# A change to a kernel

A Trainium2 kernel in raw Bass. Each change is traced through the code before it is run; then its result is given, and at the end why.

## The inputs

From the reference program:

~~~python
kernel_name = 'mk_cond_resid_d4_seqx_r4_f68d38'
~~~

The reference program's inputs, by name, type and shape:

~~~text
x: float32 [32, 256, 256]
itok_Sx32_0_1023: int32 [256, 32]
condB_uprev: float32 [32]
condB_tauraws: float32 [32]
cond_256: float32 [32, 64]
condB_bn2: float32 [32]
cond_1024: float32 [32, 256]
itok_B_0_7: int32 [32]
fside_BxSxS_0: float32 [32, 256, 256]
itok_B_0_5: int32 [32]
mask_SxS_bk0: bool [256, 256]
mask_Sx32_bk1: bool [256, 32]
L0_cond_Wq: float32 [256, 256]
L0_cond_bq: float32 [256]
L0_cond_Wk: float32 [256, 256]
L0_cond_bk: float32 [256]
L0_cond_Wv: float32 [256, 256]
L0_cond_bv: float32 [256]
L0_cond_Wo: float32 [256, 256]
L0_cond_bo: float32 [256]
L1_cond_tau_ctx: float32 []
L1_cond_Wg: float32 [256, 512]
L1_cond_bg: float32 [256]
L1_cond_Wn1: float32 [64, 256]
L1_cond_bn1: float32 [64]
L1_cond_Wsoma: float32 [256, 256]
L1_cond_bsoma: float32 [256]
L1_cond_Wtemp: float32 [256, 256]
L1_cond_btemp: float32 [256]
L1_cond_Wout: float32 [256, 256]
L1_cond_gamma: float32 [256]
L1_cond_beta: float32 [256]
L2_cond_W1: float32 [256, 1024]
L2_cond_b1: float32 [1024]
L2_cond_W2: float32 [1024, 192]
L2_cond_b2: float32 [192]
L2_cond_We: float32 [8, 1024, 64]
L2_cond_be: float32 [8, 64]
L3_cond_braak_embed: float32 [6, 256]
~~~

## The kernel

This version passes the check below. Parts that the changes do not touch are left out, as marked.

~~~python
from contextlib import contextmanager, ExitStack
import concourse.bass as bass
from concourse import mybir
F32 = mybir.dt.float32
F32R = mybir.dt.float32r
BF16 = mybir.dt.bfloat16
I32 = mybir.dt.int32
U8 = mybir.dt.uint8
ALU = mybir.AluOpType
ACT = mybir.ActivationFunctionType
AX = mybir.AxisListType
P = 128
S = 256
D = 256
C = D // P
HEADS, DH = 16, 16
# ... lines 17 to 19 left out
GROUPS = 8
TERMS = 3
E_BUFS = 4
def at_least(eng, sem, value):
    if isinstance(value, int) and value <= 0:
        return
    eng.wait_ge(sem, value)
def landed(n, par):
    return 8 * (n - par) + 16
@contextmanager
def pairs(eng, first, end):
    with eng.Fori(0, (end - first) // 2) as i:
        yield i * 2 + first
def attention_layer(nc, sem_ctx, ctx, t, X, NB, consts):
    def sb(name, shape, dt):
        return ctx.enter_context(nc.sbuf_tensor("a_" + name, shape, dt))
    def ps(name, shape, dt=F32):
        return ctx.enter_context(nc.psum_tensor("a_" + name, shape, dt))
    def sem(name):
        return sem_ctx.enter_context(nc.semaphore("a_" + name))
    ident, ident_bf, iota_bf = consts["ident"], consts["ident_bf"], consts["iota_bf"]
    wq, wk, wv, wo = (sb(n, [P, C, D], F32) for n in ("wq", "wk", "wv", "wo"))
    bias = sb("bias", [P, 4, C], F32)
    bq = sb("bq", [P, C], F32)
# ... lines 44 to 50 stand in the diff
    e = [sb(f"e{i}", [P, 4, S], F32) for i in range(E_BUFS)]
    top = sb("top", [P, C, HEADS], F32)
    max_row = sb("max_row", [HEADS, S], F32R)
    raw_v = [sb(f"raw{half}", [P, C, S], F32) for half in range(2)]
    den, rden = sb("den", [P, 32], F32), sb("rden", [P, 32], F32)
    den_rows, r_rows = (nc.dram_tensor("a_" + n, [4, 2, C * S], F32).ap() for n in ("den_rows", "r_rows"))
    r_rep = sb("r_rep", [P, C, S], F32)
    att = sb("att", [P, C, S], F32)
    u_all = sb("u_all", [P, NB], F32)
# ... lines 60 to 66 stand in the diff
    val_f = sb("val_f", [P, C, K_SPARSE], F32)
    hot = sb("hot", [P, K_SPARSE, S], BF16)
# ... lines 69 to 81 stand in the diff
    bank1 = ps("bank1", [P, C, S])
    d_const, d_idx, d_u, d_mask, d_w, d_b = (sem(n) for n in ("d_const", "d_idx", "d_u", "d_mask", "d_w", "d_b"))
    const_cast, lam_done, g_step, scaled, lam_exp = (sem(n) for n in ("const_cast", "lam", "g_step", "scaled", "lam_exp"))
    hot_done, hot_mm, cnt_done = sem("hot"), sem("hot_mm"), sem("cnt")
    setup_mm, bo_done, setup_done = sem("setup_mm"), sem("bo"), sem("setup_done")
    d_xs, d_x = [sem("d_xs0"), sem("d_xs1")], sem("d_x")
    stack_free = [sem("stack_free0"), sem("stack_free1")]
    proj_q, proj_k, proj_v = sem("proj_q"), sem("proj_k"), sem("proj_v")
    qf_done, kf_done, hi_done, lo_done, v_done = (sem(n) for n in ("qf", "kf", "hi", "lo", "v"))
    d_stack, d_max = [sem("d_stack0"), sem("d_stack1")], sem("d_max")
    s_done, red_done = sem("s_done"), sem("red_done")
    t_done, exp_done, p_done, pv_done = sem("t_done"), sem("exp_done"), sem("p_done"), sem("pv_done")
    mt_done, mrow_done = sem("mt_done"), sem("mrow_done")
# ... lines 95 to 102 stand in the diff
        body(1, 1, True, True, True)
        if NB > 4:
            with pairs(eng, 2, NB - 2) as n:
                body(n, 0, True, True, True)
                body(n + 1, 1, True, True, True)
        body(NB - 2, 0, False, True, True)
        body(NB - 1, 1, False, False, True)
    STACK_DMAS = 2 * TERMS * 2
    CONSTS = ("ident", "iota")
    def members(g):
        half, cc, chunk = g // 4, g // 2 % 2, g % 2
        return half, cc, 2 * half + cc, chunk
    block = ctx.enter_context(nc.Block())
    @block.sync
    def _(sp):
# ... lines 118 to 120 left out
            sp.dma_start(consts[name][:], t[name]).then_inc(d_const, 16)
        sp.dma_start(u_all[:], t["u"].partition_broadcast(P)).then_inc(d_u, 16)
        for i, name in enumerate(("bq", "bk", "bv", "bo")):
            sp.dma_start(bias[:, i], t[name]).then_inc(d_b, 16)
        for w, name in ((wq, "wq"), (wk, "wk"), (wv, "wv"), (wo, "wo")):
# ... lines 126 to 133 stand in the diff
            for done, term, first, step in ((hi_done, 0, 1, 1), (lo_done, 1, 1, 2), (lo_done, 2, 0, 2)):
# ... lines 135 to 141 stand in the diff
            sp.wait_ge(mrow_done, n + 1)
            for r in range(2):
                sp.dma_start(st[par][64 * r + 48:64 * r + 49, 0].bitcast(F32), max_row[8 * r:8 * r + 8].bitcast(F32))\
                  .then_inc(d_max, 16)
        stack(0, 0, 0)
        stack(0, 0, 1)
        stack(1, 1, 0)
        maxima(0, 0)
        def staged(n, par):
            sp.wait_ge(proj_v, n - 1)
            sp.dma_start(xs[par][:], t["xT"][bass.ds(n, 1)].rearrange("o (k p) s -> p (o k) s", p=P)
                         if not isinstance(n, int) else t["xT"][n].rearrange("(k p) s -> p k s", p=P)).then_inc(d_xs[par], 16)
        def body(n, par, stage, proj, maxi):
            if maxi:
                stack(n + 1, 1 - par, 1)
            at_least(sp, d_x, n * 16)
            sp.dma_start(X[:, :, bass.ds(n * S, S)] if not isinstance(n, int) else X[:, :, n * S:n * S + S],
                         t["xT"][bass.ds(n, 1)].rearrange("o (k p) s -> p (o k) s", p=P)
                         if not isinstance(n, int) else t["xT"][n].rearrange("(k p) s -> p k s", p=P)).then_inc(d_x, 16)
            if proj:
# ... lines 162 to 164 left out
            if maxi:
# ... lines 166 to 178 left out
    def _(pool):
        for half in stack_free:
            pool.sem_inc(half, 2)
        for i in range(2):
            for r in range(2):
                pool.memset(st[i][64 * r + 32:64 * r + 64, 1].bitcast(F32), -1.0).then_inc(zero, 1)
            pool.wait_ge(zero, 3 * i + 2)
# ... lines 186 to 220 stand in the diff
            xo = X[:, :, n * S:n * S + S] if isinstance(n, int) else X[:, :, bass.ds(n * S, S)]
            pool.tensor_tensor(xo, delta[:], xo, ALU.add).then_inc(x1_done, 1)
        def denominators(n):
            at_least(pool, d_den, n * 16)
            for half in range(2):
# ... lines 226 to 240 stand in the diff
            pool.dma_start(r_rep[:].rearrange("p c s -> p (c s)"),
                           r_rows.rearrange("j h s -> (j h) s").unsqueeze(1).to_broadcast([8, DH, C * S])).then_inc(d_rep, 16)
# ... lines 243 to 267 stand in the diff
    @block.vector
    def _(dve):
        done = [0]
        def link(ins):
            done[0] += 1
            ins.then_inc(g_step, 1)
            dve.wait_ge(g_step, done[0])
# ... lines 275 to 277 left out
        link(dve.tensor_scalar(idx_f[:], idx_f[:], 1.0, None, ALU.add))
        link(dve.tensor_tensor(idx_f[:], idx_f[:], val_f[:], ALU.mult))
        link(dve.tensor_scalar(idx_f[:], idx_f[:], -1.0, None, ALU.add))
        dve.wait_ge(d_const, 16 * len(CONSTS))
        dve.tensor_copy(ident_bf[:], ident[:]).then_inc(const_cast, 1)
        dve.tensor_copy(iota_bf[:], consts["iota"][:]).then_inc(const_cast, 1)
        dve.wait_ge(const_cast, 2)
        for k in range(C):
            for j in range(K_SPARSE):
                if k:
                    dve.wait_ge(hot_mm, j + 1)
# ... lines 289 to 307 stand in the diff
        link(dve.tensor_scalar(absent[:], cnt[:], 0.0, NEG, ALU.is_equal, ALU.mult))
        dve.wait_ge(setup_mm, 1)
        dve.tensor_tensor(bo_all[:], ps_t[1][:, 0, 0:C], bias[:, 3], ALU.add).then_inc(bo_done, 1)
        dve.wait_ge(setup_mm, 2)
        link(dve.tensor_copy(cnt_t[:], ps_t[0][:]))
        dve.wait_ge(bo_done, 1)
        dve.sem_inc(setup_done, 1)
        def row_max(n, g):
# ... lines 316 to 324 stand in the diff
            if g == 0:
                dve.wait_ge(w_ready, n + 1)
            buf = e[g % E_BUFS]
            dve.scalar_tensor_tensor(out=buf[:], in0=buf[:], scalar=BIG,
                                     in1=w_t[par][:, kc].unsqueeze(1).to_broadcast([P, 4, S]),
                                     op0=ALU.min, op1=ALU.mult).then_inc(p_done, 1)
# ... lines 331 to 334 left out
        def normalize(n):
            dve.wait_ge(d_rep, 16 * (n + 1))
            dve.wait_ge(d_merge, 64 * (n + 1))
            at_least(dve, wo_done, n)
            dve.tensor_tensor(att[:], raw_v[0][:], r_rep[:], ALU.mult).then_inc(att_done, 1)
        def body(n, par, proj, maxi, finish):
            for g in range(GROUPS):
                if maxi:
# ... lines 343 to 351 stand in the diff
            row_max(0, g)
        batches(dve, body)
        reciprocal(NB - 1)
        normalize(NB - 1)
    @block.scalar
    def _(act):
        act.wait_ge(d_u, 16)
        act.activation(lam[:], u_all[:], ACT.Exp, scale=-5.0).then_inc(lam_exp, 1)
        act.wait_ge(d_w, 16 * 4)
        act.wait_ge(d_b, 16 * 4)
        act.activation(wq[:], wq[:], ACT.Copy, scale=0.25).then_inc(scaled, 1)
        act.activation(bq[:], bias[:, 0], ACT.Copy, scale=0.25).then_inc(scaled, 1)
        act.wait_ge(scaled, 2)
        def whole_q(n):
            act.wait_ge(proj_q, n + 1)
            at_least(act, lo_done, n)
            for c in range(C):
                act.activation(full[:, 0, c], bank0[:, c], ACT.Identity, bias=bq[:, c:c + 1]).then_inc(qf_done, 1)
        def whole_k(n):
            act.wait_ge(proj_k, n + 1)
            at_least(act, lo_done, n)
# ... lines 373 to 385 stand in the diff
            for k in range(C):
                ins = act.activation(delta[:, k], bank0[:, k], ACT.Identity, bias=bo_all[:, k:k + 1])
            ins.then_inc(delta_done, 1)
        def values(n, par):
            act.wait_ge(proj_v, n + 1)
            if not (isinstance(n, int) and n < 2):
                act.wait_ge(pv_done, (n - 1) * GROUPS)
            for half in range(2):
                src = bank0[:].rearrange("p k (c h e) -> p (k c) h e", c=C, h=2)[:, :, half].rearrange("p a (j d) -> p a j d", j=4)
                dst = v_pad[par][:].rearrange("p k (c h j) w -> p (k c) h j w", c=C, h=2)[:, :, half, :, 16 * half:16 * half + 16]
                ins = act.activation(dst, src, ACT.Copy)
            ins.then_inc(v_done, 1)
        def exps(n, g):
            if not (isinstance(n, int) and n == 0 and g < E_BUFS):
                act.wait_ge(pv_done, n * GROUPS + g - E_BUFS + 1)
            for r in range(2):
                act.wait_ge(t_done, 2 * (n * GROUPS + g) + r + 1)
                act.activation(e[g % E_BUFS][:, 2 * r:2 * r + 2], ps_t[r][:], ACT.Exp).then_inc(exp_done, 1)
        def max_rows(n):
            act.wait_ge(mt_done, n + 1)
            if not (isinstance(n, int) and n == 0):
                act.wait_ge(d_max, 32 * n)
            act.activation(max_row[:], bank1[0:HEADS, 0], ACT.Copy).then_inc(mrow_done, 1)
        def raw(n, half):
# ... lines 410 to 432 stand in the diff
                    raw(n, 0)
                if g == 7 and finish:
                    projected(n - 1)
            if maxi:
# ... lines 437 to 439 left out
        act.activation(decay[:], lam[:], ACT.Exp, scale=-1.0).then_inc(lam_exp, 1)
        for n in range(2):
            whole_q(n)
            whole_k(n)
# ... lines 444 to 453 stand in the diff
        def project_q(n, par):
            pe.wait_ge(d_xs[par], landed(n, par))
            if isinstance(n, int) and n < 4:
                if n == 2:
# ... lines 458 to 485 left out
        def count(k):
            for j in range(K_SPARSE):
                pe.wait_ge(hot_done, k * K_SPARSE + j + 1)
                pe.matmul(ps_v[0][:, k], ident_bf[:], hot[:, j], start=(j == 0), stop=(j == K_SPARSE - 1)).then_inc(hot_mm, 1)
        def turn_counts():
            pe.wait_ge(cnt_done, 1)
            for qc in range(C):
                for kc in range(C):
                    ins = pe.transpose(ps_t[0][:, kc, qc * P:qc * P + P], cnt[:, qc, kc * P:kc * P + P], ident[:])
            ins.then_inc(setup_mm, 1)
        def score_rows(n, par, g):
            half, cc, j, qc = members(g)
            if g == 0:
# ... lines 499 to 515 stand in the diff
                pe.wait_ge(d_max, 32 * (n + 1))
            if not (isinstance(n, int) and n == 0 and g == 0):
                pe.wait_ge(exp_done, 2 * (n * GROUPS + g))
            for c in range(C):
                for r in range(2):
                    rows = slice(64 * r, 64 * r + 49)
                    ins = pe.matmul(ps_t[r][:, c], st[par][rows, 1, j, c, kc * P:kc * P + P], st[par][rows, 0, j, c],
# ... lines 523 to 525 left out
        def mix_values(n, par, g):
            half, cc, _, kc = members(g)
            pe.wait_ge(p_done, n * GROUPS + g + 1)
            if g == 0:
                pe.wait_ge(v_done, n + 1)
                if not (isinstance(n, int) and n == 0):
                    pe.wait_ge(raw_done, 2 * n - 1)
            if g == 4:
                at_least(pe, raw_done, 2 * n)
            for j in range(4):
                ins = pe.matmul(ps_v[half][32 * j:32 * j + 32, cc], v_pad[par][:, kc, 4 * (2 * cc + half) + j], e[g % E_BUFS][:, j],
                                start=(g % 4 == 0), stop=(g % 4 == 3), tile_position=(0, 32 * j), skip_group_check=True)
                if j == 2 and g % 4 == 1:
# ... lines 539 to 545 stand in the diff
                pe.wait_ge(kf_done, n + 2)
            for qc in range(C):
                ins = pe.transpose(bank1[0:HEADS, 0, qc * P:qc * P + P], top[:, qc], ident[:])
            ins.then_inc(mt_done, 1)
        def project_out(n):
# ... lines 551 to 560 left out
        def body(n, par, proj, maxi, finish):
            for g in range(GROUPS):
                if maxi:
                    score_rows(n + 1, 1 - par, g)
                score_cols(n, par, g)
                if g == 0 and proj:
                    project_q(n + 2, par)
                if g == 1 and proj:
                    project_k(n + 2, par)
                if g == 7 and finish:
                    project_out(n - 1)
                if maxi and g in (4, 5):
# ... lines 573 to 575 left out
            if maxi:
                transpose_max(n + 1)
            mix_values(n, par, GROUPS - 2)
            mix_values(n, par, GROUPS - 1)
# ... lines 580 to 582 left out
        for m in range(C):
            for k in range(C):
                ins = pe.matmul(ps_t[1][:, 0, m:m + 1], wo[:, k, m * P:m * P + P], bias[:, 2, k:k + 1],
# ... lines 586 to 598 left out
        for g in range(GROUPS):
# ... lines 600 to 609 left out
def trace_layer(nc, sem_ctx, ctx, t, X, NB, consts):
    def sb(name, shape, dt=F32):
        return ctx.enter_context(nc.sbuf_tensor("b_" + name, shape, dt))
    def ps(name, shape, dt=F32):
        return ctx.enter_context(nc.psum_tensor("b_" + name, shape, dt))
    def sem(name):
        return sem_ctx.enter_context(nc.semaphore("b_" + name))
# ... lines 617 to 622 left out
    parts = lambda n, shape: (sb(n + "_hi", shape, F32R), sb(n + "_lo", shape, F32R))
    wg_p, wn1_p = parts("wg", [P, 2 * C, D]), parts("wn1", [P, C, HID1])
    wsoma_p, wtemp_p, wout_p = (parts(n, [P, C, D]) for n in ("wsoma", "wtemp", "wout"))
    x_p = [parts(f"x{i}", [P, C, S]) for i in range(2)]
    ctx_p, temp_p, mixed_p = (parts(n, [P, C, S]) for n in ("ctx", "temp", "mixed"))
# ... lines 628 to 677 left out
    pA = ps("pA", [P, C, S])
    pB = ps("pB", [P, 2, S])
    pS = [ps(f"pS{i}", [P, 2, D]) for i in range(2)]
    pL = [ps(f"pL{i}", [P, C, S]) for i in range(2)]
    pY = ps("pY", [P, C, S])
    pZ = ps("pZ", [P, C, S])
    d_tab, w_hi, w_lo, ones_done = sem("d_tab"), sem("w_hi"), sem("w_lo"), sem("ones")
    xhi_done, xlo_done, chi_done, clo_done, temphi_done, templo_done, mixhi_done, mixlo_done = (
        sem(n) for n in ("xhi", "xlo", "chi", "clo", "temphi", "templo", "mixhi", "mixlo"))
    d_in, v_step, a_set, a_bl, pe_set, set_done = (sem(n) for n in ("d_in", "v_step", "a_set", "a_bl", "pe_set", "set_done"))
    ctx_done, wg_done, thg_done, gated_done = (sem(n) for n in ("ctx", "wg", "thg", "gated"))
    h1_done, gelu1_done, mod_done, thm_done, modst_done, vmod = (sem(n) for n in ("h1", "gelu1", "mod", "thm", "modst", "vmod"))
    modt_done, tht_done, modt_ready, dec_done = (sem(n) for n in ("modt", "tht", "modt_ready", "dec"))
    gt_done, gtev_done = sem("gt"), sem("gtev")
    st_done, sw_done, yin_done, yev_done, ytr_done = (sem(n) for n in ("st", "sw", "yin", "yev", "ytr"))
    lag_done, prod_done, inner_done, temp_done = (sem(n) for n in ("lag", "prod", "inner", "temp"))
    soma_mm, soma_done, gate_mm, tho_done, mixed_done = (sem(n) for n in ("soma_mm", "soma", "gate_mm", "tho", "mixed"))
    out_mm, sq_done, var_mm, std_done, rstd_done, normed_done, scaled_done, x2_done = (
        sem(n) for n in ("out_mm", "sq", "var_mm", "std", "rstd", "normed", "scaled", "x2"))
# ... lines 697 to 703 left out
    def rows(w):
# ... lines 705 to 724 left out
    def _(pool):
# ... lines 726 to 728 left out
        for i, (w, (hi, lo)) in enumerate(((wn1, wn1_p), (wg, wg_p), (wsoma, wsoma_p), (wtemp, wtemp_p))):
            pool.tensor_tensor(lo[:], w[:], hi[:].bitcast(F32), ALU.subtract).then_inc(w_lo, 1)
# ... lines 731 to 739 left out
        def residual(n):
            pool.wait_ge(scaled_done, n + 1)
            pool.tensor_tensor(xn(n), scaled[:], xn(n), ALU.add).then_inc(x2_done, 1)
        def low_inputs(n, par):
            pool.wait_ge(xhi_done, n + 1)
            pool.tensor_tensor(x_p[par][1][:], xn(n), x_p[par][0][:].bitcast(F32), ALU.subtract).then_inc(xlo_done, 1)
            pool.wait_ge(chi_done, n + 1)
            pool.tensor_tensor(ctx_p[1][:], ctx_e[:], ctx_p[0][:].bitcast(F32), ALU.subtract).then_inc(clo_done, 1)
# ... lines 748 to 760 left out
    def _(dve):
        done = [0]
        def link(ins):
            done[0] += 1
            ins.then_inc(v_step, 1)
            dve.wait_ge(v_step, done[0])
# ... lines 767 to 813 left out
        dve.sem_inc(set_done, 1)
# ... lines 815 to 821 left out
        def modulation(n, par):
# ... lines 823 to 825 left out
            dve.tensor_scalar(mod_st[par][:], th_m[:], 0.5, 1.0, ALU.mult, ALU.add).then_inc(vmod, 1)
            low = slice(TRACES, 2 * TRACES)
            dve.tensor_scalar(mod_f[low], th_m[low], 0.5, 1.0, ALU.mult, ALU.add).then_inc(vmod, 1)
            dve.wait_ge(vmod, 2 * n + 2)
            dve.tensor_tensor(mod_st[par][low], mod_f[low], mod_st[par][low].bitcast(F32), ALU.subtract).then_inc(modst_done, 1)
# ... lines 831 to 836 left out
        def lag_sum(n, par, lag):
# ... lines 838 to 840 left out
            if lag == 0:
                at_least(dve, temp_done, n)
                dve.tensor_tensor(rows(inner), rows(gated[par]), rows(pL[0]), ALU.mult).then_inc(prod_done, 1)
                return
            pr = rows(prod[lag % 2]).rearrange("p (a j) -> p a j", j=STEP)[:, :, 0:STEP - lag]
            dve.tensor_tensor(pr, g[:, :, 0:STEP - lag], m[:, :, 0:STEP - lag], ALU.mult).then_inc(prod_done, 1)
# ... lines 847 to 850 left out
            dve.tensor_tensor(y, y, pr, ALU.add).then_inc(inner_done, 1)
        def total(n):
# ... lines 853 to 855 left out
            dve.tensor_tensor(temporal[:], inner[:], pY[:], ALU.add).then_inc(temp_done, 1)
        def low_temporal(n):
            dve.wait_ge(temphi_done, n + 1)
            dve.tensor_tensor(temp_p[1][:], temporal[:], temp_p[0][:].bitcast(F32), ALU.subtract).then_inc(templo_done, 1)
        def low_mixed(n):
            dve.wait_ge(mixhi_done, n + 1)
            dve.tensor_tensor(mixed_p[1][:], mixed[:], mixed_p[0][:].bitcast(F32), ALU.subtract).then_inc(mixlo_done, 1)
# ... lines 863 to 868 left out
        def norm(n):
# ... lines 870 to 874 left out
            dve.tensor_tensor(normed[:], pZ[:], rstd[:].unsqueeze(1).to_broadcast([P, C, S]), ALU.mult).then_inc(normed_done, 1)
# ... lines 876 to 911 left out
    def _(act):
# ... lines 913 to 920 left out
        for k in range(C):
            act.activation(blend_t[:, k], blend_t[:, k], ACT.Exp, bias=bl_max[:, k:k + 1]).then_inc(a_bl, 1)
# ... lines 923 to 932 left out
        act.activation(wout_p[0][:], wout[:], ACT.Copy).then_inc(w_hi, 1)
        def high_x(n, par):
            if not (isinstance(n, int) and n < 2):
                act.wait_ge(soma_mm, n - 1)
            act.activation(x_p[par][0][:], xn(n), ACT.Copy).then_inc(xhi_done, 1)
        def high_context(n):
            act.wait_ge(ctx_done, n + 1)
            at_least(act, wg_done, C * n)
            act.activation(ctx_p[0][:], ctx_e[:], ACT.Copy).then_inc(chi_done, 1)
        def high_temporal(n):
            act.wait_ge(temp_done, n + 1)
            at_least(act, gate_mm, n)
            act.activation(temp_p[0][:], temporal[:], ACT.Copy).then_inc(temphi_done, 1)
        def high_mixed(n):
            act.wait_ge(mixed_done, n + 1)
            at_least(act, out_mm, n)
            act.activation(mixed_p[0][:], mixed[:], ACT.Copy).then_inc(mixhi_done, 1)
# ... lines 950 to 955 left out
        def hidden(n):
            act.wait_ge(h1_done, n + 1)
            at_least(act, modt_done, n)
            act.activation(h1[0:HID1], pB[0:HID1, 0], ACT.Gelu, bias=bn1[:]).then_inc(gelu1_done, 1)
        def mod_rows(n):
            act.wait_ge(mod_done, n + 1)
            at_least(act, modst_done, n)
            act.activation(th_m[:], pB[0:3 * TRACES, 1], ACT.Tanh, scale=0.5).then_inc(thm_done, 1)
        def mod_cols(n):
# ... lines 965 to 969 left out
            act.activation(mod_t[:], th_t[:], ACT.Copy, scale=0.5, bias=1.0).then_inc(modt_ready, 1)
        def turned(n, par):
            act.wait_ge(gt_done, n + 1)
            if not (isinstance(n, int) and n < 2):
                act.wait_ge(st_done, (n - 1) * 4)
            act.activation(gated_t[par][:], pA[:], ACT.Copy).then_inc(gtev_done, 1)
        def spread_out(n):
            act.wait_ge(yin_done, 4 * (n + 1))
            at_least(act, ytr_done, n)
            act.activation(outer_t[:], pY[:], ACT.Copy).then_inc(yev_done, 1)
# ... lines 980 to 995 left out
        def deviation(n):
            act.wait_ge(var_mm, n + 1)
            at_least(act, rstd_done, n)
            act.activation(std[:], pB[:, 0], ACT.Sqrt, bias=eps[:]).then_inc(std_done, 1)
# ... lines 1000 to 1049 left out
    def _(pe):
# ... lines 1051 to 1062 left out
        def gate_in(n, par, m):
# ... lines 1064 to 1069 left out
            product(pA[:, m], wg_p, ctx_p, [(C + k, k) for k in range(C)], m, first=False).then_inc(wg_done, 1)
# ... lines 1071 to 1105 left out
        def spread(n, q):
            pe.wait_ge(sw_done, 4 * n + q + 1)
            if q == 0:
                at_least(pe, tho_done, n)
            for i in range(2):
                j = (2 * q + i) % 4
                ins = pe.matmul(pY[32 * j:32 * j + 32, q // 2], spread_w[:], state[q % 2][:, i],
                                start=True, stop=True, tile_position=(0, 32 * j))
            ins.then_inc(yin_done, 1)
# ... lines 1115 to 1207 left out
def expert_and_final(nc, sem_ctx, ctx, t, X, NB, consts):
    def sb(name, shape, dt=F32):
        return ctx.enter_context(nc.sbuf_tensor("c_" + name, shape, dt))
    def ps(name, shape, dt=F32):
        return ctx.enter_context(nc.psum_tensor("c_" + name, shape, dt))
    def sem(name):
        return sem_ctx.enter_context(nc.semaphore("c_" + name))
# ... lines 1215 to 1244 left out
    d_in = sem("d_in")
    d_exp, d_bias, d_emb, d_key, d_val, stored = ([sem(f"{n}{i}") for i in range(2)]
                                                  for n in ("d_exp", "d_bias", "d_emb", "d_key", "d_val", "stored"))
    d_w1, d_b1, d_w2, w_hi, w_lo = (sem(n) for n in ("d_w1", "d_b1", "d_w2", "w_hi", "w_lo"))
    xhi_done, xlo_done, ehi_done, elo_done = (sem(n) for n in ("xhi", "xlo", "ehi", "elo"))
    hid_mm, gelu_done, hhi_done, hlo_done, out_mm, x3_done = (sem(n) for n in ("hid_mm", "gelu", "hhi", "hlo", "out_mm", "x3"))
    query_done, s_mm, max_done, exp_done, inv_done, prob_done = (sem(n) for n in ("query", "s_mm", "max", "exp", "inv", "prob"))
    t_mm, pt_done, v_mm, y_done = (sem(n) for n in ("t_mm", "pt", "v_mm", "y"))
# ... lines 1253 to 1271 left out
    def _(sp):
# ... lines 1273 to 1282 left out
        def load(n, par):
# ... lines 1284 to 1288 left out
            sp.dma_start(we[par][:], t["we"][bass.ds(expert, 1)].rearrange("o p k e -> p (o k) e")).then_inc(d_exp[par], 16)
            if not (isinstance(n, int) and n < 2):
                sp.wait_ge(x3_done, n - 1)
            sp.dma_start(b2[par][SHARED - P:P, 1:2], t["be"][bass.ds(expert, 1)].rearrange("o p f -> p (o f)")).then_inc(d_bias[par], 16)
            if not (isinstance(n, int) and n < 2):
                sp.wait_ge(query_done, n - 1)
            sp.dma_start(embed[par][:], embed_all[:, bass.ds(stage, 1)].rearrange("p o f -> p (o f)")).then_inc(d_emb[par], 16)
# ... lines 1296 to 1311 left out
    def _(pool):
# ... lines 1313 to 1317 left out
        def expert_low(n, par):
            pool.wait_ge(ehi_done, n + 1)
            pool.tensor_tensor(w2b_lo[par][:, :, SHARED - P:P], we[par][:], w2b_hi[par][:, :, SHARED - P:P].bitcast(F32),
                               ALU.subtract).then_inc(elo_done, 1)
# ... lines 1322 to 1329 left out
        for par in range(2):
            pool.wait_ge(stored[par], landed(NB - 2 + par, par))
    @block.vector
    def _(dve):
        def low_x(n, par):
            dve.wait_ge(xhi_done, n + 1)
            at = slice(n * S, n * S + S) if isinstance(n, int) else bass.ds(n * S, S)
            dve.tensor_tensor(x_lo[par][:], X[:, :, at], x_hi[par][:].bitcast(F32), ALU.subtract).then_inc(xlo_done, 1)
        def split(n, r):
# ... lines 1339 to 1343 left out
            dve.tensor_tensor(hid_lo[r][:], hid[r % 2][:], hid_hi[r][:].bitcast(F32), ALU.subtract).then_inc(hlo_done, 1)
        def residual(n, par):
            dve.wait_ge(out_mm, ROUNDS * (n + 1))
            dve.wait_ge(d_bias[par], landed(n, par))
            for k in range(C):
                ins = dve.scalar_tensor_tensor(out=xn(n, k), in0=pO[:, k], scalar=b2[par][:, k:k + 1], in1=xn(n, k),
                                               op0=ALU.add, op1=ALU.add)
            ins.then_inc(x3_done, 1)
        def queries(n, par):
            dve.wait_ge(x3_done, n + 1)
            dve.wait_ge(d_emb[par], landed(n, par))
# ... lines 1355 to 1358 left out
        def maxima(n):
            dve.wait_ge(s_mm, n + 1)
            dve.tensor_reduce(neg_max[:], pS[:], AX.X, ALU.max, negate=True).then_inc(max_done, 1)
        def normalize(n):
# ... lines 1363 to 1366 left out
            for k in range(C):
                dve.tensor_scalar(prob[:, k], prob[:, k], row_inv[:, k:k + 1], None, ALU.mult).then_inc(prob_done, 1)
        def final(n, par):
            dve.wait_ge(v_mm, n + 1)
            if not (isinstance(n, int) and n < 2):
                dve.wait_ge(stored[par], landed(n - 2, par))
            at = slice(n * S, n * S + S) if isinstance(n, int) else bass.ds(n * S, S)
            dve.tensor_tensor(y[par][:], pV[:], X[:, :, at], ALU.add).then_inc(y_done, 1)
# ... lines 1375 to 1394 left out
        dve.tensor_tensor(w1_lo[:], w1[:], w1_hi[:].bitcast(F32), ALU.subtract).then_inc(w_lo, 1)
# ... lines 1396 to 1410 left out
    def _(act):
        def high_x(n, par):
# ... lines 1413 to 1415 left out
            act.activation(x_hi[par][:], X[:, :, at], ACT.Copy).then_inc(xhi_done, 1)
        def expert_high(n, par):
            act.wait_ge(d_exp[par], landed(n, par))
            if not (isinstance(n, int) and n < 2):
                act.wait_ge(out_mm, ROUNDS * (n - 1))
            act.activation(w2b_hi[par][:, :, SHARED - P:P], we[par][:], ACT.Copy).then_inc(ehi_done, 1)
        def hidden(n, r):
# ... lines 1423 to 1425 left out
            for i in range(2):
                ins = act.activation(hid[r % 2][:, i], pH[r][:, i], ACT.Gelu, bias=b1[:, 2 * r + i:2 * r + i + 1])
            ins.then_inc(gelu_done, 1)
        def exps(n):
# ... lines 1430 to 1432 left out
            for k in range(C):
                ins = act.activation(prob[:, k], pS[:, k], ACT.Exp, bias=neg_max[:, k:k + 1], accum_out=row_sum[:, k:k + 1])
            ins.then_inc(exp_done, 1)
        def turned(n):
            act.wait_ge(t_mm, n + 1)
            at_least(act, v_mm, n)
            act.activation(prob_t[:], pT[:], ACT.Copy).then_inc(pt_done, 1)
        def body(n, par, ahead, splits, has_3):
# ... lines 1441 to 1447 left out
            if has_3:
                turned(n - 1)
# ... lines 1450 to 1456 left out
        act.activation(w1_hi[:], w1[:], ACT.Copy).then_inc(w_hi, 1)
        high_x(1, 1)
        act.wait_ge(d_w2, 16)
        act.activation(w2a_hi[:], w2[:, :, 0:P], ACT.Copy)
        for i in range(2):
            ins = act.activation(w2b_hi[i][:, :, 0:SHARED - P], w2[:, :, P:SHARED], ACT.Copy)
# ... lines 1463 to 1469 left out
        turned(NB - 1)
    @block.tensor
    def _(pe):
# ... lines 1473 to 1485 left out
        def output(n, par, r):
# ... lines 1487 to 1490 left out
            for i in range(2):
                m = 2 * r + i
                for half, (hi, lo) in enumerate(((w2a_hi, w2a_lo), (w2b_hi[par], w2b_lo[par]))):
                    for term, (w, h) in enumerate(((hi, hid_hi[r]), (lo, hid_hi[r]), (hi, hid_lo[r]))):
                        ins = pe.matmul(pO[:, half], w[:, m], h[:, i], start=(m == 0 and half == 0 and term == 0),
                                        stop=(m == HC - 1 and half == 1 and term == 2), skip_group_check=True)
            ins.then_inc(out_mm, 1)
        def scores(n, par):
            pe.wait_ge(query_done, n + 1)
            pe.wait_ge(d_key[par], landed(n, par))
# ... lines 1501 to 1512 left out
        def mix_values(n, par):
            pe.wait_ge(pt_done, n + 1)
            pe.wait_ge(d_val[par], landed(n, par))
# ... lines 1516 to 1546 left out
def build_program(nc, t):
    NB = t["xT"].shape[0]
    with ExitStack() as whole:
        X = whole.enter_context(nc.sbuf_tensor("x_all", [P, C, NB * S], F32))
        shapes = {"ident": ([P, P], F32), "iota": ([P, S], F32), "ident_bf": ([P, P], BF16), "iota_bf": ([P, S], BF16)}
        consts = {name: whole.enter_context(nc.sbuf_tensor(name, *shape)) for name, shape in shapes.items()}
        for layer in (attention_layer, trace_layer, expert_and_final):
            with ExitStack() as tiles:
                layer(nc, whole, tiles, t, X, NB, consts)
# ... lines 1556 to 1559 left out
    before = np.concatenate([STEP * np.arange(CHUNKS)[None] - 1 - p[:, None],
                             STEP * np.arange(LATE, CHUNKS)[None] - 1 - P - p[:, None]], 1)
# ... lines 1562 to 1567 left out
def layouts(a):
    import numpy as np
    def turned(w):
        return w.T
    def column(b):
        return b.reshape(-1, P).T
    heads = np.array([8 * (j % 2) + 4 * (j // 2) + 2 * half + cc for cc in range(C) for half in range(2) for j in range(4)])
# ... lines 1575 to 1577 left out
        return slots(w).reshape((C, 2, 4, DH) + w.shape[1:]).swapaxes(1, 2).reshape(w.shape)
    l0, l1, l2 = ({k[8:]: v for k, v in a.items() if k.startswith(p)} for p in ("L0_cond_", "L1_cond_", "L2_cond_"))
    wn2 = np.concatenate([turned(a["cond_256"]), a["condB_bn2"][None]])
    out = {
        "xT": a["x"].transpose(0, 2, 1),
# ... lines 1583 to 1589 stand in the diff
        "bg": column(l1["bg"]), "bn1": l1["bn1"].reshape(-1, 1), "bsoma": column(l1["bsoma"]),
        "btemp": column(l1["btemp"]), "gamma": column(l1["gamma"]), "beta": column(l1["beta"]),
        "tau_c": l1["tau_ctx"].reshape(1), "tau_col": np.tile(a["condB_tauraws"], P // TRACES).reshape(P, 1),
        "tau_row": a["condB_tauraws"], "blend_t": turned(a["cond_1024"]),
        "w1": l2["W1"], "b1": column(l2["b1"]), "w2": l2["W2"], "b2": l2["b2"].reshape(-1, 1),
# ... lines 1595 to 1604 left out
    data = layouts({name: np.asarray(a) for name, a in inputs.items()})
# ... lines 1606 to 1616 left out
~~~

## The check

Each version is built for the chip and then run in the instruction-level simulator with its race detector on. The run must end, and the outputs must be finite and agree with the reference within bounds. A version can fail by a data race, a semaphore race, a deadlock, NaN or inf, wrong values, a read of memory that it has not written, or a refusal by the build. The simulator fills memory that was never written with NaN and refuses most reads of bytes that still belong to an earlier tile.

## Change 1, to the kernel above

~~~diff
--- before.py
+++ after.py
@@ -44,7 +44,7 @@
     bo_all = sb("bo_all", [P, C], F32)
     xs = [sb(f"xs{i}", [P, C, S], F32) for i in range(2)]
     full = sb("full", [P, 2, C, S], F32)
-    split = sb("split", [P, 4, C, S], F32R)
+    split = [sb(f"split{i}", [P, 4, C, S], F32R) for i in range(2)]
     delta = sb("delta", [P, C, S], F32)
     st = [sb(f"st{i}", [P, 2, 4, C, S], F32R) for i in range(2)]
     v_pad = [sb(f"v_pad{i}", [P, C, HEADS, 32], F32) for i in range(2)]
@@ -60,7 +60,7 @@
     lam = sb("lam", [P, NB], F32)
     decay = sb("decay", [P, NB], F32)
     mix = sb("mix", [P, NB, 4], F32)
-    mix_m, mix_w = sb("mix_m", [P, 4], F32), sb("mix_w", [P, 4], F32)
+    mix_n = [sb(f"mix{i}", [P, 4], F32) for i in range(2)]
     idx_i = sb("idx_i", [P, C, K_SPARSE], I32)
     idx_f = sb("idx_f", [P, C, K_SPARSE], F32)
     val_u = sb("val_u", [P, C, K_SPARSE], U8)
@@ -69,13 +69,12 @@
     cnt = sb("cnt", [P, C, S], F32)
     cnt_t = sb("cnt_t", [P, C, S], F32)
     absent = sb("absent", [P, C, S], F32)
-    msk_u = sb("msk_u", [P, 2, C, S], U8)
-    off = sb("off", [P, C, S], F32)
+    msk_u = sb("msk_u", [P, C, S], U8)
     off_t = sb("off_t", [P, C, S], F32)
-    t_off, t_sparse = sb("t_off", [P, C, S], F32), sb("t_sparse", [P, C, S], F32)
+    dense_w, sparse_w = sb("dense_w", [P, C, S], F32), sb("sparse_w", [P, C, S], F32)
     w_t = [sb(f"w_t{i}", [P, C, S], F32) for i in range(2)]
     add_m = [sb(f"add_m{i}", [P, C, S], BF16) for i in range(2)]
-    ps_s = [ps(f"s{r}", [P, C, S]) for r in range(2)]
+    ps_s = ps("s", [P, 2, C, S])
     ps_t = [ps(f"t{r}", [P, C, S]) for r in range(2)]
     ps_v = [ps(f"v{half}", [P, C, S]) for half in range(2)]
     bank0 = ps("bank0", [P, C, S])
@@ -95,8 +94,7 @@
     raw_done, rden_done = sem("raw"), sem("rden")
     d_row, d_den, d_r, d_rep, d_merge = (sem(n) for n in ("d_row", "d_den", "d_r", "d_rep", "d_merge"))
     att_done, wo_done, x1_done, delta_done = (sem(n) for n in ("att", "wo", "x1", "delta"))
-    mix_done, mixm_done, mixw_done, m_step, w_step, w_ready, m_ready = (
-        sem(n) for n in ("mix", "mixm", "mixw", "m_step", "w_step", "w_ready", "m_ready"))
+    mix_done, mixn_done, parts_done, w_ready, m_ready = (sem(n) for n in ("mix", "mixn", "parts", "w_ready", "m_ready"))
     zero, pool_seen = sem("zero"), sem("pool_seen")
     def batches(eng, body):
         body(0, 0, True, True, False)
@@ -126,8 +124,7 @@
             sp.dma_start(w[:], t[name].rearrange("(k p) e -> p k e", p=P)).then_inc(d_w, 16)
         for n in range(2):
             sp.dma_start(xs[n][:], t["xT"][n].rearrange("(k p) s -> p k s", p=P)).then_inc(d_xs[n], 16)
-        sp.dma_start(msk_u[:, 0], t["mask"].rearrange("(k p) s -> p k s", p=P)).then_inc(d_mask, 16)
-        sp.dma_start(msk_u[:, 1], t["maskT"].rearrange("(k p) s -> p k s", p=P)).then_inc(d_mask, 16)
+        sp.dma_start(msk_u[:], t["maskT"].rearrange("(k p) s -> p k s", p=P)).then_inc(d_mask, 16)
         sp.wait_ge(zero, 6)
         def stack(n, par, half):
             sp.wait_ge(stack_free[half], n + 1)
@@ -135,7 +132,7 @@
                 sp.wait_ge(done, n + 1)
                 for r in range(2):
                     for j in (2 * half, 2 * half + 1):
-                        rows = split[64 * r + 16 * j:64 * r + 16 * j + 16, first:first + step + 1:step].bitcast(F32)
+                        rows = split[par][64 * r + 16 * j:64 * r + 16 * j + 16, first:first + step + 1:step].bitcast(F32)
                         sp.dma_start(st[par][64 * r + 16 * term:64 * r + 16 * term + 16, :, j].bitcast(F32), rows)\
                           .then_inc(d_stack[half], 16)
         def maxima(n, par):
@@ -186,35 +183,27 @@
             pool.memset(v_pad[i][:], 1.0).then_inc(zero, 1)
             pool.wait_ge(zero, 3 * i + 3)
         def masks(n, par):
-            pool.tensor_copy(mix_m[:], mix[:, n] if isinstance(n, int) else mix[:, bass.ds(n, 1)].rearrange("p o f -> p (o f)"))\
-                .then_inc(mixm_done, 1)
-            at_least(pool, w_ready, n - 1 if not (isinstance(n, int) and n < 2) else n)
             at_least(pool, m_ready, n)
-            pool.wait_ge(mixm_done, n + 1)
-            pool.tensor_tensor(t_sparse[:], absent[:], mix_m[:, 0:1].unsqueeze(2).to_broadcast([P, C, S]), ALU.mult).then_inc(m_step, 1)
-            pool.tensor_scalar(t_off[:], off[:], mix_m[:, 3:4], None, ALU.mult).then_inc(m_step, 1)
-            pool.wait_ge(m_step, n * 2 + 2)
-            if not (isinstance(n, int) and n < 2):
-                pool.wait_ge(s_done, (n - 1) * 2 * GROUPS)
-            pool.tensor_tensor(add_m[par][:], t_off[:], t_sparse[:], ALU.add).then_inc(m_ready, 1)
+            if not (isinstance(n, int) and n < 2):
+                pool.wait_ge(s_done, (n - 1) * GROUPS)
+                pool.wait_ge(parts_done, n - 1)
+            pool.sem_inc(pool_seen, 1)
+            pool.tensor_copy(mix_n[par][:], mix[:, n] if isinstance(n, int) else mix[:, bass.ds(n, 1)].rearrange("p o f -> p (o f)"))\
+                .then_inc(mixn_done, 1)
+            pool.wait_ge(mixn_done, n + 1)
+            pool.tensor_tensor(add_m[par][:], absent[:], mix_n[par][:, 0:1].unsqueeze(2).to_broadcast([P, C, S]), ALU.mult)\
+                .then_inc(m_ready, 1)
         def weights(n, par):
-            pool.tensor_copy(mix_w[:], mix[:, n] if isinstance(n, int) else mix[:, bass.ds(n, 1)].rearrange("p o f -> p (o f)"))\
-                .then_inc(mixw_done, 1)
-            at_least(pool, w_ready, n)
-            pool.wait_ge(m_ready, NB if isinstance(n, int) and n + 2 > NB else (1 if isinstance(n, int) and n == 0 else n + 2))
-            pool.wait_ge(mixw_done, n + 1)
-            pool.tensor_tensor(t_sparse[:], cnt_t[:], mix_w[:, 0:1].unsqueeze(2).to_broadcast([P, C, S]), ALU.mult).then_inc(w_step, 1)
-            pool.tensor_scalar(t_off[:], off_t[:], mix_w[:, 2:3], mix_w[:, 1:2], ALU.mult, ALU.add).then_inc(w_step, 1)
-            pool.wait_ge(w_step, n * 2 + 2)
+            pool.wait_ge(parts_done, n + 1)
             if not (isinstance(n, int) and n < 2):
                 pool.wait_ge(p_done, (n - 1) * GROUPS)
-            pool.tensor_tensor(w_t[par][:], t_off[:], t_sparse[:], ALU.add).then_inc(w_ready, 1)
-        def low_parts(n):
+            pool.tensor_tensor(w_t[par][:], dense_w[:], sparse_w[:], ALU.add).then_inc(w_ready, 1)
+        def low_parts(n, par):
             pool.wait_ge(hi_done, n + 1)
-            if not (isinstance(n, int) and n == 0):
+            if not (isinstance(n, int) and n < 2):
                 for half in d_stack:
-                    pool.wait_ge(half, n * 16 * STACK_DMAS)
-            pool.tensor_tensor(split[:, 0::3], full[:], split[:, 1:3].bitcast(F32), ALU.subtract).then_inc(lo_done, 1)
+                    pool.wait_ge(half, (n - 1) * 16 * STACK_DMAS)
+            pool.tensor_tensor(split[par][:, 0::3], full[:], split[par][:, 1:3].bitcast(F32), ALU.subtract).then_inc(lo_done, 1)
         def residual(n):
             pool.wait_ge(delta_done, n + 1)
             pool.wait_ge(d_x, 16 * (n + 1))
@@ -226,15 +215,19 @@
                 pool.wait_ge(raw_done, 2 * n + half + 1)
                 pool.sem_inc(pool_seen, 1)
                 pool.dma_start(den_rows[:, half], raw_v[half][16 * (1 - half)::32].rearrange("j c s -> j (c s)")).then_inc(d_row, 16)
+        def compact(n):
             pool.wait_ge(d_row, 32 * (n + 1))
             at_least(pool, rden_done, n)
             pool.sem_inc(pool_seen, 1)
             pool.dma_start(den[:], den_rows.rearrange("j h (m k) -> (j h m) k", k=32)).then_inc(d_den, 16)
-        def spread(n):
+            for j in range(4):
+                pool.dma_start(raw_v[0][32 * j + 16:32 * j + 32], raw_v[1][32 * j + 16:32 * j + 32]).then_inc(d_merge, 16)
+        def reciprocal_rows(n):
             pool.wait_ge(rden_done, n + 1)
             at_least(pool, d_rep, n * 16)
             pool.sem_inc(pool_seen, 1)
             pool.dma_start(r_rows.rearrange("j h (m k) -> (j h m) k", k=32), rden[:]).then_inc(d_r, 16)
+        def spread(n):
             pool.wait_ge(d_r, 16 * (n + 1))
             at_least(pool, att_done, n)
             pool.sem_inc(pool_seen, 1)
@@ -243,25 +236,31 @@
         def body(n, par, proj, maxi, finish):
             if finish:
                 denominators(n - 1)
+            if maxi:
+                weights(n + 1, 1 - par)
+            if not (isinstance(n, int) and n < 2):
+                residual(n - 2)
+            if finish:
+                compact(n - 1)
+            if proj:
+                low_parts(n + 2, par)
+            if finish:
+                reciprocal_rows(n - 1)
+                spread(n - 1)
             if proj:
                 masks(n + 2, par)
-            if finish:
-                spread(n - 1)
-            if maxi:
-                weights(n + 1, 1 - par)
-            if proj:
-                low_parts(n + 2)
-            if finish:
-                residual(n - 1)
-        low_parts(0)
+        low_parts(0, 0)
+        low_parts(1, 1)
         pool.wait_ge(mix_done, 1)
         pool.wait_ge(setup_done, 1)
         masks(0, 0)
-        low_parts(1)
+        masks(1, 1)
         weights(0, 0)
-        masks(1, 1)
         batches(pool, body)
         denominators(NB - 1)
+        compact(NB - 1)
+        residual(NB - 2)
+        reciprocal_rows(NB - 1)
         spread(NB - 1)
         residual(NB - 1)
         pool.wait_ge(x1_done, NB)
@@ -289,19 +288,15 @@
                 dve.tensor_scalar(hot[:, j], iota_bf[:], idx_f[:, k, j:j + 1], None, ALU.is_equal).then_inc(hot_done, 1)
         dve.wait_ge(lam_exp, 1)
         dve.tensor_scalar(lam[:], lam[:], 10.0, None, ALU.mult).then_inc(lam_done, 1)
-        dve.wait_ge(d_mask, 16 * 2)
-        link(dve.tensor_copy(off[:], msk_u[:, 0]))
-        link(dve.tensor_copy(off_t[:], msk_u[:, 1]))
-        link(dve.tensor_scalar(off[:], off[:], -1.0, 1.0, ALU.mult, ALU.add))
+        dve.wait_ge(d_mask, 16)
+        link(dve.tensor_copy(off_t[:], msk_u[:]))
         link(dve.tensor_scalar(off_t[:], off_t[:], -1.0, 1.0, ALU.mult, ALU.add))
         dve.wait_ge(lam_done, 1)
         dve.wait_ge(lam_exp, 2)
         link(dve.tensor_scalar(mix[:, :, 0], lam[:], 1.0, None, ALU.is_ge))
         link(dve.tensor_scalar(mix[:, :, 1], mix[:, :, 0], -1.0, 1.0, ALU.mult, ALU.add))
         link(dve.tensor_scalar(decay[:], decay[:], -1.0, None, ALU.add))
-        link(dve.tensor_tensor(mix[:, :, 2], mix[:, :, 1], decay[:], ALU.mult))
-        link(dve.tensor_scalar(lam[:], lam[:], 1.0, -1.0, ALU.min, ALU.mult))
-        dve.tensor_tensor(mix[:, :, 3], mix[:, :, 1], lam[:], ALU.mult).then_inc(mix_done, 1)
+        dve.tensor_tensor(mix[:, :, 2], mix[:, :, 1], decay[:], ALU.mult).then_inc(mix_done, 1)
         dve.wait_ge(hot_mm, C * K_SPARSE)
         dve.tensor_copy(cnt[:], ps_v[0][:]).then_inc(cnt_done, 1)
         dve.wait_ge(cnt_done, 1)
@@ -316,9 +311,9 @@
             half, cc, j, qc = members(g)
             if g == 0:
                 at_least(dve, mt_done, n)
-            for r in range(2):
-                dve.wait_ge(s_done, 2 * (n * GROUPS + g) + r + 1)
-                dve.tensor_reduce(top[:, qc, 8 * r + 2 * j:8 * r + 2 * j + 2], ps_s[r][:], AX.X, ALU.max).then_inc(red_done, 1)
+            dve.wait_ge(s_done, n * GROUPS + g + 1)
+            dve.tensor_reduce(top[:, qc].rearrange("p (r j c) -> p r j c", r=2, j=4)[:, :, j], ps_s[:], AX.X, ALU.max)\
+               .then_inc(red_done, 1)
         def weigh(n, par, g):
             kc = g % 2
             dve.wait_ge(exp_done, 2 * (n * GROUPS + g + 1))
@@ -343,9 +338,9 @@
                     row_max(n + 1, g)
                 if g > 0:
                     weigh(n, par, g - 1)
-                if g == 2 and finish:
+                if g == 3 and finish:
                     reciprocal(n - 1)
-                if g == 5 and finish:
+                if g == 6 and finish:
                     normalize(n - 1)
             weigh(n, par, GROUPS - 1)
         for g in range(GROUPS):
@@ -373,13 +368,13 @@
             for c in range(C):
                 ins = act.activation(full[:, 1, c], bank1[:, c], ACT.Identity, bias=bias[:, 1, c:c + 1])
             ins.then_inc(kf_done, 1)
-        def high_parts(n):
-            if not (isinstance(n, int) and n == 0):
+        def high_parts(n, par):
+            if not (isinstance(n, int) and n < 2):
                 for half in d_stack:
-                    act.wait_ge(half, n * 16 * STACK_DMAS)
+                    act.wait_ge(half, (n - 1) * 16 * STACK_DMAS)
             act.wait_ge(qf_done, C * (n + 1))
             act.wait_ge(kf_done, n + 1)
-            act.activation(split[:, 1:3], full[:], ACT.Copy).then_inc(hi_done, 1)
+            act.activation(split[par][:, 1:3], full[:], ACT.Copy).then_inc(hi_done, 1)
         def projected(n):
             act.wait_ge(wo_done, n + 1)
             at_least(act, x1_done, n)
@@ -410,23 +405,23 @@
             act.wait_ge(pv_done, n * GROUPS + 4 * (half + 1))
             at_least(act, att_done, n)
             act.activation(raw_v[half][:], ps_v[half][:], ACT.Copy).then_inc(raw_done, 1)
-        def merge(n):
-            act.wait_ge(d_row, 32 * (n + 1))
-            act.wait_ge(raw_done, 2 * (n + 1))
-            for j in range(4):
-                act.dma_start(raw_v[0][32 * j + 16:32 * j + 32], raw_v[1][32 * j + 16:32 * j + 32]).then_inc(d_merge, 16)
+        def weight_parts(n, par):
+            act.wait_ge(mixn_done, n + 1)
+            at_least(act, w_ready, n)
+            act.activation(dense_w[:], off_t[:], ACT.Identity, bias=mix_n[par][:, 1:2], scale=mix_n[par][:, 2:3])
+            act.activation(sparse_w[:], cnt_t[:], ACT.Copy, scale=mix_n[par][:, 0:1]).then_inc(parts_done, 1)
         def body(n, par, proj, maxi, finish):
             for g in range(GROUPS):
                 exps(n, g)
-                if g == 1 and finish:
-                    merge(n - 1)
+                if g == 0 and maxi:
+                    weight_parts(n + 1, 1 - par)
                 if proj:
                     if g == 0:
                         whole_q(n + 2)
                     elif g == 1:
                         whole_k(n + 2)
                     elif g == 2:
-                        high_parts(n + 2)
+                        high_parts(n + 2, par)
                 if g == 6 and maxi:
                     values(n + 1, 1 - par)
                 if g == 6:
@@ -444,10 +439,10 @@
             if n == 0:
                 act.wait_ge(zero, 6)
                 values(0, 0)
-            high_parts(n)
+            high_parts(n, n)
+        weight_parts(0, 0)
         max_rows(0)
         batches(act, body)
-        merge(NB - 1)
         projected(NB - 1)
     @block.tensor
     def _(pe):
@@ -499,17 +494,16 @@
                 pe.wait_ge(m_ready, n + 1)
             if g % 4 == 0:
                 pe.wait_ge(d_stack[half], (n + 1) * 16 * STACK_DMAS)
+            if not (isinstance(n, int) and n == 0 and g == 0):
+                pe.wait_ge(red_done, n * GROUPS + g)
             for r in range(2):
-                if not (isinstance(n, int) and n == 0 and g == 0):
-                    pe.wait_ge(red_done, 2 * (n * GROUPS + g) + r - 1)
-                pe.matmul(ps_s[r][:], ident_bf[:], add_m[par][:, qc].unsqueeze(1).to_broadcast([P, C, S]), start=True, stop=False)
+                pe.matmul(ps_s[:, r], ident_bf[:], add_m[par][:, qc].unsqueeze(1).to_broadcast([P, C, S]), start=True, stop=False)
             for c in range(C):
                 for r in range(2):
                     rows = slice(64 * r, 64 * r + 48)
-                    ins = pe.matmul(ps_s[r][:, c], st[par][rows, 0, j, c, qc * P:qc * P + P], st[par][rows, 1, j, c],
+                    ins = pe.matmul(ps_s[:, r, c], st[par][rows, 0, j, c, qc * P:qc * P + P], st[par][rows, 1, j, c],
                                     start=False, stop=(c == C - 1), tile_position=(64 * r, 0))
-                    if c == C - 1:
-                        ins.then_inc(s_done, 1)
+            ins.then_inc(s_done, 1)
         def score_cols(n, par, g):
             half, cc, j, kc = members(g)
             if g == 0:
@@ -539,7 +533,7 @@
                     ins.then_inc(stack_free[g // 4], 1)
             ins.then_inc(pv_done, 1)
         def transpose_max(n):
-            pe.wait_ge(red_done, (n + 1) * 2 * GROUPS)
+            pe.wait_ge(red_done, (n + 1) * GROUPS)
             if isinstance(n, int) and n == NB - 1:
                 pe.wait_ge(mrow_done, n)
             else:
@@ -1583,7 +1577,7 @@
         "wq": turned(l0["Wq"]), "wk": turned(l0["Wk"]), "wv": turned(slots(l0["Wv"])), "wo": head_rows(turned(l0["Wo"])),
         "bq": column(l0["bq"]), "bk": column(l0["bk"]), "bv": column(head_rows(l0["bv"])), "bo": column(l0["bo"]),
         "idx": a["itok_Sx32_0_1023"], "valid": a["mask_Sx32_bk1"],
-        "mask": a["mask_SxS_bk0"], "maskT": turned(a["mask_SxS_bk0"]),
+        "maskT": turned(a["mask_SxS_bk0"]),
         "u": a["condB_uprev"],
         "wg": turned(l1["Wg"]), "wn1": turned(l1["Wn1"]), "wn2": wn2, "wn2_3": np.tile(wn2, (1, 3)),
         "wsoma": turned(l1["Wsoma"]), "wtemp": turned(l1["Wtemp"]), "wout": turned(l1["Wout"]),
~~~

### Trace

1. Hunks in order.
 - `split` becomes two F32R buffers, by parity.
 - `mix_m`/`mix_w` become `mix_n[2]`, each [P, 4].
 - `msk_u` loses a half, `off` goes, and `t_off`/`t_sparse` become `dense_w`/`sparse_w`. `ps_s` becomes one [P, 2, C, S] tensor.
 - Semaphores `mixm`, `mixw`, `m_step`, `w_step` go; `mixn` and `parts` come.
 - SP loads `maskT` only, and `stack` reads `split[par]`.
 - Pool: `masks`, `weights`, `low_parts`, `compact`, `reciprocal_rows`, the body order, prologue and tail change.
 - DVE: `off` and the `mix[:, :, 3]` write go; `row_max` is one reduce; `reciprocal` moves to g=3 and `normalize` to g=6.
 - ACT: `high_parts` takes a parity, `merge` goes, `weight_parts` comes.
 - PE: `ps_s[:, r]`, with one `s_done` and one `red_done` per group. The host drops `mask`.

2. `ps_s`: 2 x 2 x 256 x 4 = 4096 B per partition, two banks, replacing two tensors of 2048 B. Each `ps_s[:, r]` is 512 fp32, so one matmul stays in one bank. The reduce takes [P, 2, 2, 256]. Its output `top[:, qc]` viewed (r=2, j=4, c=2) at j is [P, 2, 2], element 8r+2j+c, the same as the old slice. Legal.

3. `s_done`/`red_done`: `ins.then_inc(s_done, 1)` sits on the last matmul (c=1, r=1). MATMULs complete in program order, so it covers both banks. DVE waits n*8+g+1; PE waits `red_done` n*8+g before overwriting. For n=0, g=1 that is 1, the first reduce. `transpose_max` waits 8(n+1). The counts agree.

4. Dropping the soft mask from `add_m`: does the maximum stay usable? `mix[..., 3]` held the negative of min(lam, 1) in dense mode, so leaving it out raises the subtracted maximum by at most 1. Softmax divides that out, and the decay still enters through `mix[..., 2]` in the weights. Values hold.

5. `mix_n`: `pool.tensor_copy(mix_n[par][:], mix[:, n] ...)` copies all four columns of `mix = sb("mix", [P, NB, 4], F32)`. The printed writers fill columns 0, 1 and 2; the diff removes `dve.tensor_tensor(mix[:, :, 3], ...)`. Column 3 has no printed writer, so the copy takes unwritten bytes, which are NaN. Only columns 0:1, 1:2 and 2:3 are consumed later, so the NaN does not reach a score or weight. This is a real unwritten read, whose consequence depends on whether a copy of an unused NaN is reported.

6. `mix_n`, `dense_w`, `sparse_w` reuse: `masks(n)` waits `parts_done` n-1, so `weight_parts(n-2)` has read that parity, and `m_ready` n covers earlier mask products. `weight_parts(n)` waits `mixn_done` n+1 and `w_ready` n, so `weights(n-1)` has read both buffers. `parts_done` is on the second ACT instruction behind the first, in a strict FIFO queue. `add_m[par]` is freed by `s_done` (n-1)*8. For n=2 these are 1, 2, 2 and 8. Closed.

7. Merge on Pool: `compact` waits `d_row` 32(n+1), so both denominator reads of `raw_v` have ended before rows 32j+16 to 32j+31 are overwritten, and Pool has already passed `raw_done` 2n+2. Four DMAs give 64 per n, matching `normalize`. The next `raw` waits `att_done`. Closed.

8. Residual one body later: `projected(n-1)` at ACT g=7 waits `x1_done` n-1, met by `residual(n-2)` in Pool body n. Bodies 0 and 1 skip it; body 2 does batch 0; the tail does NB-2 and NB-1. Count NB. `reciprocal_rows` in body n follows `low_parts(n+2)`, which needs ACT g=2; DVE g=3 and g=6 wait on work Pool reaches. No cycle appears in the printed calls.

9. `split` and `d_stack`. A stack half issues STACK_DMAS = 12 transfers, 192 counts on `d_stack[half]`. In the old code `low_parts(1)` and `high_parts(1)` waited `d_stack` 192 on both halves, so `lo_done` 2 and `hi_done` 2 could not arrive until stack 0 had landed. Now both skip that wait for n < 2. Does anything else keep stack 1 behind stack 0?

10. SP prologue: `stack(0, 0, 0)`, `stack(0, 0, 1)`, `stack(1, 1, 0)`, then `maxima(0, 0)`. The third call waits `stack_free[0]` 2, given at once by `pool.sem_inc(half, 2)`, then `hi_done` 2 and `lo_done` 2. Those come from ACT `high_parts(1, 1)` and Pool `low_parts(1, 1)`, neither of which now looks at `d_stack`. SP has no printed wait on `d_stack[0]` between the calls; `maxima(0, 0)` comes only afterwards.

11. So stack 0 and stack 1 of half 0 can be in flight together, 24 transfers on one semaphore. PE `score_rows(0, 0, 0)` waits `d_stack[0]` >= 192 and reads `st[0]`. With, for example, 160 from stack 0 and 32 from stack 1, the wait passes while two transfers into `st[0]` are open. The Trainium skill's DMA page says that two DMAs in flight sharing a semaphore can satisfy a wait before the earlier one has landed, and that the same queue does not order completions.

12. Could PE be past its wait before stack 1 is released? `score_rows` at g=0 waits `m_ready` 1, from `masks(0, 0)`, which Pool issues after `low_parts(1, 1)` with its `hi_done` 2 wait. Stack 1 is therefore released independently of PE's wait, and nothing holds it until PE has passed. The suspicion stands.

13. Later trips: `stack(n+1, ..., 1)` waits `stack_free[1]` n+2, whose last count comes from PE mixing batch n-1 after PE has passed `score_rows(n, 4)` and its `d_stack[1]` wait. Stack(1, 1, 1) follows `maxima(0, 0)`, hence batch 0's rows. Those trips are ordered; the hole is half 0 at the start.

14. Ranking. Two faults stand: the 192 wait that stack 0's and stack 1's increments can both meet, and the copy of `mix` column 3. The copy runs earlier, but its NaN feeds nothing, so a report is less sure; it may still appear as NaN or an unwritten read. The missing order on `d_stack[0]` is structural on every schedule and is what a race detector looks for. The forecast is a semaphore race on `d_stack0`.

Verdict before the run: it fails with a semaphore race (chance of passing: 8 in 100).

### Result

The version read memory that it had not written, or went out of bounds.

~~~text
RuntimeError: Attempt to read data for sbuf tensor a_mix (id: 43) accessed memory that's partially uninitialized
~~~

## Trying a fix

Step 5 found it: `a_mix` is the tensor `mix`, whose column 3 lost its only printed writer, so the copy into `mix_n[par]` reads unwritten bytes. Both tensors need three columns. The early stop leaves the `d_stack[0]` race of steps 10 to 12 open; SP must wait between stacks.

~~~diff
--- before.py
+++ after.py
@@ -60,6 +60,6 @@
     lam = sb("lam", [P, NB], F32)
     decay = sb("decay", [P, NB], F32)
-    mix = sb("mix", [P, NB, 4], F32)
-    mix_n = [sb(f"mix{i}", [P, 4], F32) for i in range(2)]
+    mix = sb("mix", [P, NB, 3], F32)
+    mix_n = [sb(f"mix{i}", [P, 3], F32) for i in range(2)]
     idx_i = sb("idx_i", [P, C, K_SPARSE], I32)
     idx_f = sb("idx_f", [P, C, K_SPARSE], F32)
@@ -143,4 +143,5 @@
         stack(0, 0, 0)
         stack(0, 0, 1)
+        sp.wait_ge(d_stack[0], 16 * STACK_DMAS)
         stack(1, 1, 0)
         maxima(0, 0)
~~~

Columns 0 to 2 are all written before `mix_done`, and only they are consumed, so the copy reads nothing unwritten. The new SP wait for 192 puts stack 1's increments after those PE counts; the twelve transfers are already issued, so it cannot deadlock. Later stacks follow PE's wait through `stack_free`. A left-out line that uses column 3, or a further hidden race or cycle in the reordered Pool body, is the remaining risk; both seem less likely than a pass. Chance of passing: 78 in 100.

The patched version passed the check.

The pass, a run in the simulator, confirms that the unwritten read is gone. It does not show that the race would have been reported, since the patched version also adds the SP wait. The patch cures both and gives up the overlap of `stack(0, 0, 0)` with `stack(1, 1, 0)`. "Later stacks follow PE's wait through `stack_free`" is false for `stack(1, 1, 1)`: it follows `maxima(0, 0)`.

## Why change 1 failed

The deciding rule is the check's own: a `tensor_copy` that reads memory that the version has not written fails it, whether or not the value is used later. Before the change, the deleted write, ordered by `mix_done`, had filled column 3 ahead of the copies into `mix_m` and `mix_w`. On a chip the stray value would only be moved, as the printed code uses no fourth column of `mix_n`.

The trace in hindsight. Step 14 ranked the faults wrongly. It put the copy second because "its NaN feeds nothing, so a report is less sure". Like the end of step 5, that left open whether the check reports a value that is never used, whereas the stated check lists the read itself. Step 14 also granted that "The copy runs earlier". `masks(0, 0)` makes the copy before its `m_ready` increment, and `score_rows` waits for `m_ready` before its `d_stack` wait. The read was therefore both certain and first met.

The second fault, in steps 9 to 12, holds up against the code: stack 1's increments on `d_stack[0]` were ordered neither after PE's wait nor after the increments it counts. The failing run does not test it, since the simulator stopped at the read. The patched version supplies the second of those orders with a wait on SP before `stack(1, 1, 0)`.

To carry over. When a change deletes the write of one column of a table, check every read that still covers that column. Under this check such a read by a `tensor_copy` fails if nothing else has written the column before it, even if the value is never used afterwards.
